# A change to a kernel

A Trainium2 kernel in Tile for eight cores. Each change is traced through the code before it is run; then its result is given, and at the end why.

## The reference

~~~python
import numpy as np
import jax
import jax.numpy as jnp
def _softmax(x, axis=-1):
    return jax.nn.softmax(x, axis=axis)
def _gelu(x):
    return jax.nn.gelu(x, approximate=True)
def _silu(x):
    return jax.nn.silu(x)
def _sigmoid(x):
    return jax.nn.sigmoid(x)
def _layernorm(x, axis=-1, eps=1e-05):
    m = jnp.mean(x, axis=axis, keepdims=True)
    v = jnp.var(x, axis=axis, keepdims=True)
    return (x - m) / jnp.sqrt(v + eps)
def _scatter_add(tgt, idx, src, axis=0):
    return tgt.at[idx].add(src)
def _segment_sum(src, seg, n):
    return jax.ops.segment_sum(src, seg, n)
kernel_name = 'mk_xattn_ffn_d1_seqx_r4_336b1c'
def setup_float32(seed: int=0):
    np.random.seed(seed)
    _w = jnp.asarray
    def _rec_inputs():
        import jax
        import jax.numpy as jnp
        _rk = jax.random.key(0)
        x = -0.0002928 + 1 * jax.random.normal(jax.random.fold_in(_rk, 1), (8, 256, 256), jnp.float32)
        _lenS = 256 - jax.random.randint(jax.random.fold_in(_rk, 7), (8,), 0, max(1, 256 // 4) + 1, jnp.int32)
        _lenS2 = 256 - jax.random.randint(jax.random.fold_in(_rk, 8), (8,), 0, max(1, 256 // 4) + 1, jnp.int32)
        _ctx_1024P = jax.random.normal(jax.random.fold_in(_rk, 11), (8, 16, 256), jnp.float32)
        _ctx_1024c = jax.random.dirichlet(jax.random.fold_in(_rk, 511), 0.3 * jnp.ones((16,), jnp.float32), (8, 256))
        _ctx_1024t = jnp.einsum('bsk,bkd->bsd', _ctx_1024c, _ctx_1024P)
        _ctx_1024t = _ctx_1024t * jax.lax.rsqrt(jnp.mean(jnp.square(_ctx_1024t)) + 1e-12) * 0.953939
        ctx_1024 = -1.39393e-06 + 0.999914 * (_ctx_1024t + 0.3 * jax.random.normal(jax.random.fold_in(_rk, 611), (8, 256, 256), jnp.float32))
        return (x, ctx_1024)
    x, ctx_1024 = _rec_inputs()
    def _L0_xattn_setup():
        import jax, jax.numpy as jnp
        import numpy as np
        E_PHI = 256
        E_F = 256
        HID = 256
        N_HEADS = 16
        HEAD_DIM = HID // N_HEADS
        key = jax.random.key(0)
        ks = jax.random.split(key, 9)
        B, S = (2, 512)
        s = 0.02
        return {'q': jax.random.normal(ks[0], (B, S, E_PHI), jnp.float32), 'k': jax.random.normal(ks[1], (B, S, E_PHI), jnp.float32), 'v': jax.random.normal(ks[2], (B, S, E_F), jnp.float32), 'W_q': jax.random.normal(ks[3], (E_PHI, HID), jnp.float32) * s, 'W_k': jax.random.normal(ks[4], (E_PHI, HID), jnp.float32) * s, 'W_v': jax.random.normal(ks[5], (E_F, HID), jnp.float32) * s, 'b_v': jax.random.normal(ks[6], (HID,), jnp.float32) * s, 'W_o': jax.random.normal(ks[7], (HID, E_F), jnp.float32) * s, 'b_o': jax.random.normal(ks[8], (E_F,), jnp.float32) * s}
    _L0_xattn_all = _L0_xattn_setup()
    _L0_xattn_in = {k: v for k, v in _L0_xattn_all.items() if k in ('W_q', 'W_k', 'W_v', 'b_v', 'W_o', 'b_o')}
    del _L0_xattn_all
    def _L0_ffn_setup():
        import jax, jax.numpy as jnp
        import numpy as np
        E = 8
        K = 2
        CAP_FACTOR = 1.0
        key = jax.random.key(0)
        k0, k1, k2, k3 = jax.random.split(key, 4)
        B, S, M, H = (4, 512, 256, 1024)
        x = jax.random.normal(k0, (B, S, M), jnp.float32)
        wg = jax.random.normal(k1, (M, E), jnp.float32) * 0.02
        w1 = jax.random.normal(k2, (E, M, H), jnp.float32) * 0.02
        b1 = jnp.zeros((E, H), jnp.float32)
        w2 = jax.random.normal(k3, (E, H, M), jnp.float32) * 0.02
        b2 = jnp.zeros((E, M), jnp.float32)
        return {'x': x, 'wg': wg, 'w1': w1, 'b1': b1, 'w2': w2, 'b2': b2}
    _L0_ffn_all = _L0_ffn_setup()
    _L0_ffn_in = {k: v for k, v in _L0_ffn_all.items() if k in ('wg', 'w1', 'b1', 'w2', 'b2')}
    del _L0_ffn_all
    return {'x': x, 'ctx_1024': ctx_1024, 'L0_xattn_W_q': _L0_xattn_in['W_q'], 'L0_xattn_W_k': _L0_xattn_in['W_k'], 'L0_xattn_W_v': _L0_xattn_in['W_v'], 'L0_xattn_b_v': _L0_xattn_in['b_v'], 'L0_xattn_W_o': _L0_xattn_in['W_o'], 'L0_xattn_b_o': _L0_xattn_in['b_o'], 'L0_ffn_wg': _L0_ffn_in['wg'], 'L0_ffn_w1': _L0_ffn_in['w1'], 'L0_ffn_b1': _L0_ffn_in['b1'], 'L0_ffn_w2': _L0_ffn_in['w2'], 'L0_ffn_b2': _L0_ffn_in['b2']}
def reference_float32(x, ctx_1024, L0_xattn_W_q, L0_xattn_W_k, L0_xattn_W_v, L0_xattn_b_v, L0_xattn_W_o, L0_xattn_b_o, L0_ffn_wg, L0_ffn_w1, L0_ffn_b1, L0_ffn_w2, L0_ffn_b2):
    import jax
    import jax.numpy as jnp
    def _L0_xattn_ref(q, k, v, W_q, W_k, W_v, b_v, W_o, b_o):
        import jax, jax.numpy as jnp
        import numpy as np
        E_PHI = 256
        E_F = 256
        HID = 256
        N_HEADS = 16
        HEAD_DIM = HID // N_HEADS
        B, S, _ = q.shape
        qh = (q @ W_q).reshape(B, S, N_HEADS, HEAD_DIM)
        kh = (k @ W_k).reshape(B, S, N_HEADS, HEAD_DIM)
        vh = (v @ W_v + b_v).reshape(B, S, N_HEADS, HEAD_DIM)
        scale = 1.0 / jnp.sqrt(jnp.float32(HEAD_DIM))
        scores = jnp.einsum('bihd,bjhd->bhij', qh, kh) * scale
        i = jnp.arange(S)[:, None]
        j = jnp.arange(S)[None, :]
        keep = (j < i) | (i == 0) & (j == 0)
        scores = jnp.where(keep, scores, jnp.float32(-jnp.inf))
        probs = jax.nn.softmax(scores, axis=-1)
        attn = jnp.einsum('bhij,bjhd->bihd', probs, vh).reshape(B, S, HID)
        return attn @ W_o + b_o
    def _L0_ffn_ref(x, wg, w1, b1, w2, b2):
        import jax, jax.numpy as jnp
        import numpy as np
        E = 8
        K = 2
        CAP_FACTOR = 1.0
        B, S, M = x.shape
        N = B * S
        capacity = int(CAP_FACTOR * K * N // E)
        xt = x.reshape(N, M)
        logits = xt @ wg
        scores = jax.nn.softmax(logits, axis=-1)
        topv, topi = jax.lax.top_k(scores, K)
        topv = topv / jnp.sum(topv, axis=-1, keepdims=True)
        masks = jax.nn.one_hot(topi.T, E, dtype=jnp.int32)
        flat = masks.reshape(K * N, E)
        locs = jnp.cumsum(flat, axis=0) - 1
        pos = jnp.sum(locs * flat, axis=-1).reshape(K, N).T
        valid = pos < capacity
        gate = topv * valid.astype(topv.dtype)
        pos_c = jnp.where(valid, pos, 0)
        xk = xt[:, None, :] * valid[..., None].astype(xt.dtype)
        disp = jnp.zeros((E, capacity, M), xt.dtype)
        disp = disp.at[topi, pos_c].add(xk)
        h = jax.nn.relu(jnp.einsum('ecm,emh->ech', disp, w1) + b1[:, None, :])
        y = jnp.einsum('ech,ehm->ecm', h, w2) + b2[:, None, :]
        out = jnp.sum(gate[..., None] * y[topi, pos_c], axis=1)
        return out.reshape(B, S, M)
    x = x + _L0_xattn_ref(_layernorm(x, axis=-1), ctx_1024, ctx_1024, L0_xattn_W_q, L0_xattn_W_k, L0_xattn_W_v, L0_xattn_b_v, L0_xattn_W_o, L0_xattn_b_o)
    x = x + _L0_ffn_ref(_layernorm(x, axis=-1), L0_ffn_wg, L0_ffn_w1, L0_ffn_b1, L0_ffn_w2, L0_ffn_b2)
    return x
_drawn_inputs = setup_float32
def setup_float32(seed=0):
    import zlib
    import numpy as np
    out = dict(_drawn_inputs(seed))
    spreads = {'L0_ffn_b1': (0.0, 0.1), 'L0_ffn_b2': (0.0, 0.1)}
    factors = {'L0_xattn_W_q': 7.937, 'L0_xattn_W_k': 7.055, 'L0_xattn_b_v': 4.772}
    for name, (base, spread) in spreads.items():
        noise = np.random.default_rng([zlib.crc32(name.encode()), seed]).standard_normal(out[name].shape)
        drawn = base * np.exp(spread * noise) if base else spread * noise
        out[name] = jnp.asarray(drawn.astype(out[name].dtype))
    for name, factor in factors.items():
        out[name] = (out[name] * factor).astype(out[name].dtype)
    return out
def setup_inputs():
    return {k: jnp.asarray(v).astype(jnp.bfloat16) for k, v in setup_float32(0).items()}
def reference(**inputs):
    out = reference_float32(**{k: v.astype(jnp.float32) for k, v in inputs.items()})
    return jax.tree.map(lambda v: v.astype(jnp.bfloat16), out)
~~~

## The kernel

This version passes the check below.

~~~python
import contextlib
import numpy as np
import ml_dtypes
import concourse.bass as bass
from concourse import mybir
from concourse.libnrt import PhysicalAddress, get_dma_mask_from_physical, logical_to_physical_core_id
BF = mybir.dt.bfloat16
F32 = mybir.dt.float32
I32 = mybir.dt.int32
U32 = mybir.dt.uint32
ET = mybir.EngineType
ALU = mybir.AluOpType
ACT = mybir.ActivationFunctionType
AX = mybir.AxisListType
R8 = ("core_a", "core_b", "hbm")
NEG = -1.0e30
C_ID, C_ON, C_KR, A_END = 0, 128, 256, 258
C_N0, C_N1, C_T0, C_T1, M_END = 0, 128, 256, 384, 512
C_US, C_IO, C_E8, C_END = 0, 128, 640, 648
def input_shard_spec():
    return {"x": (R8, None, None), "ctx_1024": (R8, None, None)}
def _tables():
    p = np.arange(128)[:, None]
    f = np.arange(128)[None, :]
    a = np.zeros((128, A_END), np.float32)
    a[:, C_ID:C_ID + 128] = p == f
    a[:, C_KR] = -(p[:, 0] % 32 == 16).astype(np.float32)
    a[:, C_ON:C_ON + 128] = 1.0
    m = np.zeros((128, M_END), np.float32)
    c = np.zeros((128, C_END), np.float32)
    strict = np.where(f < p, 0.0, NEG)
    first = strict.copy()
    first[0, 0] = 0.0
    m[:, C_N0:C_N0 + 128] = first
    m[:, C_N1:C_N1 + 128] = strict
    m[:, C_T0:C_T0 + 128] = first.T
    m[:, C_T1:C_T1 + 128] = strict.T
    c[:, C_US:C_US + 128] = p < f
    c[:, C_IO:C_IO + 512] = np.arange(512)[None, :] - 256.0
    c[:, C_E8:C_E8 + 8] = np.arange(8)[None, :]
    rank = np.zeros((8, 128, 8), np.float32)
    for r in range(8):
        rank[r, :, :r] = 1.0
    bf = ml_dtypes.bfloat16
    return a.astype(bf), m.astype(bf), c.astype(bf), rank
def kernel(tc, ins, outs):
    nc = tc.nc
    out = outs[0]
    V, S, G, T = nc.vector, nc.scalar, nc.gpsimd, nc.tensor
    atab, mtab, ctab, rtab = _tables()
    atab = nc.inline_tensor(atab, "atab")
    mtab = nc.inline_tensor(mtab, "mtab")
    ctab = nc.inline_tensor(ctab, "ctab")
    rtab = nc.inline_tensor(rtab, "rtab")
    with contextlib.ExitStack() as es:
        cp = es.enter_context(tc.tile_pool(name="consts", bufs=1))
        wp = es.enter_context(tc.tile_pool(name="weights", bufs=1))
        ap = es.enter_context(tc.tile_pool(name="acts", bufs=1))
        tp = es.enter_context(tc.tile_pool(name="tmp", bufs=2))
        ps = es.enter_context(tc.tile_pool(name="ps", bufs=1, space=bass.MemoryType.PSUM))
        def big(name, shape=(128, 512), dt=F32):
            return ps.tile(list(shape), dt, tag="w", bufs=4, name=name)
        def ex(name, shape=(128, 512), dt=F32):
            return ps.tile(list(shape), dt, tag="e", bufs=2, name=name)
        def one(name, shape=(128, 512), dt=F32):
            return ps.tile(list(shape), dt, tag="q", bufs=2, name=name)
        S.preload_act_table_set("natural_log_exp_and_others")
        x_sb = ap.tile([128, 2, 256], BF, name="x_sb")
        c_sb = ap.tile([128, 2, 256], BF, name="c_sb")
        cta = cp.tile([128, A_END], BF, name="cta")
        mt = cp.tile([128, M_END], BF, name="mt")
        ct = cp.tile([128, C_END], BF, name="ct")
        wraw = {n: wp.tile([128, 2, 256], BF, name="w" + n) for n in "qkvo"}
        ld = lambda n: ins["L0_xattn_W_" + n][:, :].rearrange("(k p) f -> p k f", p=128)
        rt = cp.tile([128, 8], F32, name="rt")
        brow = cp.tile([1, 256], BF, name="brow")
        bvb = cp.tile([128, 256], BF, name="bvb")
        wg = wp.tile([128, 2, 8], BF, name="wg")
        b1p = cp.tile([128, 128], BF, name="b1p")
        boT = cp.tile([128, 2], BF, name="boT")
        b2sb = cp.tile([8, 256], BF, name="b2sb")
        nc.sync.dma_start(out=x_sb[:], in_=ins["x"][0].rearrange("(a p) d -> p a d", p=128))
        nc.scalar.dma_start(out=c_sb[:], in_=ins["ctx_1024"][0].rearrange("(a p) d -> p a d", p=128))
        nc.sync.dma_start(out=cta[:], in_=atab[:, :])
        nc.sync.dma_start(out=wraw["q"][:], in_=ld("q"))
        nc.sync.dma_start(out=wraw["k"][:], in_=ld("k"))
        nc.sync.dma_start(out=mt[:], in_=mtab[:, :])
        nc.sync.dma_start(out=wg[:], in_=ins["L0_ffn_wg"][:, :].rearrange("(k p) e -> p k e", p=128))
        nc.sync.dma_start(out=wraw["v"][:], in_=ld("v"))
        nc.sync.dma_start(out=wraw["o"][:], in_=ld("o"))
        nc.sync.dma_start(out=bvb[:], in_=ins["L0_xattn_b_v"][:].unsqueeze(0).to_broadcast([128, 256]))
        nc.sync.dma_start(out=brow[:], in_=ins["L0_xattn_b_o"][:].unsqueeze(0))
        nc.sync.dma_start(out=boT[:], in_=ins["L0_xattn_b_o"][:].rearrange("(k p) -> p k", p=128))
        nc.sync.dma_start(out=ct[:], in_=ctab[:, :])
        nc.sync.dma_start(out=b2sb[:], in_=ins["L0_ffn_b2"][:, :])
        nc.sync.dma_start(out=b1p[0:64, :], in_=ins["L0_ffn_b1"][:, :].rearrange("e (t p) -> (e t) p", p=128))
        w1, w2 = [], []
        for e in range(8):
            a = wp.tile([128, 2, 1024], BF, name=f"w1_{e}")
            b = wp.tile([128, 8, 256], BF, name=f"w2_{e}")
            nc.sync.dma_start(out=a[:], in_=ins["L0_ffn_w1"][e].rearrange("(k p) h -> p k h", p=128))
            nc.sync.dma_start(out=b[:], in_=ins["L0_ffn_w2"][e].rearrange("(k p) h -> p k h", p=128))
            if e == 1:
                pid = nc.sync.partition_id()
                nc.sync.dma_start(out=rt[:], in_=rtab[bass.ds(pid, 1), :, :].rearrange("o p r -> (o p) r"))
            w1.append(a)
            w2.append(b)
        ident = cta[:, C_ID:C_ID + 128]
        ones = cta[:, C_ON:C_ON + 128]
        ustrict = ct[:, C_US:C_US + 128]
        zz = cp.tile([128, 512], BF, name="zz")
        wqp = wp.tile([128, 2, 16, 32], BF, name="wqp")
        wkp = wp.tile([128, 2, 16, 32], BF, name="wkp")
        krow = cp.tile([128, 1], F32, name="krow")
        eps = cp.tile([128, 1], F32, name="eps")
        mpad = ap.tile([128, 2, 16, 32], BF, name="mpad")
        va = ap.tile([128, 2, 16, 17], BF, name="va")
        xn = ap.tile([128, 2, 256], BF, name="xn")
        cT = ap.tile([128, 2, 256], BF, name="cT")
        xT = ap.tile([128, 2, 256], BF, name="xT")
        kb = ap.tile([128, 4, 256], BF, name="kb")
        qb = ap.tile([128, 4, 256], BF, name="qb")
        qb2 = ap.tile([128, 4, 256], BF, name="qb2")
        pT = ap.tile([128, 3, 16, 128], BF, name="pT")
        mtmp = ap.tile([128, 2, 2, 2, 4], F32, name="mtmp")
        crow = cp.tile([1, 16], F32, name="crow")
        vtmp = ap.tile([128, 2, 256], F32, name="vtmp")
        xrT = ap.tile([128, 2, 256], BF, name="xrT")
        woT = wp.tile([128, 2, 256], BF, name="woT")
        wgo = wp.tile([128, 2, 2, 8], BF, name="wgo")
        wgc = wp.tile([128, 2, 8], F32, name="wgc")
        wgh = wp.tile([128, 2, 2, 8], BF, name="wgh")
        acc = ap.tile([128, 2, 256], F32, name="acc")
        x2 = ap.tile([128, 2, 256], BF, name="x2")
        at = ap.tile([128, 2, 256], BF, name="at")
        aT = ap.tile([128, 2, 256], BF, name="aT")
        rden = ap.tile([128, 2, 16], F32, name="rden")
        mx = ap.tile([128, 2, 8], F32, name="mx")
        idx = ap.tile([128, 2, 8], U32, name="idx")
        rs2 = ap.tile([128, 2], F32, name="rs2")
        nmr = ap.tile([128, 2], F32, name="nmr")
        nm = ap.tile([128, 2], F32, name="nm")
        V.memset(zz[:], 0.0)
        V.memset(wqp[:], 0.0)
        V.memset(eps[:], 1e-5)
        G.memset(wkp[:], 0.0)
        G.memset(mpad[:], 0.0)
        G.memset(va[:, :, :, 16:17], 1.0)
        G.memset(b1p[64:128, :], 0.0)
        G.memset(crow[:, 0:8], 1.0)
        G.memset(crow[:, 8:16], 0.0)
        vcopy = lambda o, i: V.tensor_copy(out=o, in_=i)
        scopy = lambda o, i: S.copy(out=o, in_=i)
        def mask4(c):
            return mt[:, c:c + 128].unsqueeze(1).to_broadcast([128, 4, 128])
        def transp_t(w, src, t):
            for k in range(2):
                T.transpose(w[:, k, :], src[:, t, k * 128:(k + 1) * 128], ident)
        sched = tc.manual_schedule(engines={ET.PE, ET.DVE, ET.Activation})
        sched.__enter__()
        warm = big("warm")
        creg = {}
        for eng, et in ((T, ET.PE), (S, ET.Activation), (V, ET.DVE)):
            for v in (1, 2, 256):
                r = nc.alloc_register(et, f"c{v}_{et.name}")
                eng.reg_mov(r, v)
                creg[et, v] = r
        def dummy(n, cols=512):
            for i in range(n):
                T.matmul(warm[:, 0:cols], lhsT=zz[:, 0:128], rhs=zz[:, 0:cols], start=True, stop=True)
        dummy(5)
        mv1 = tp.tile([128, 2, 2], F32, name="mv1")
        for t in range(2):
            st = tp.tile([128, 6], F32, name=f"st1{t}", tag="st")
            V.bn_stats(out=st[:], in_=x_sb[:, t, :])
            V.bn_aggr(out=mv1[:, t, :], in_=st[:])
        rs1 = tp.tile([128, 2], F32, name="rs1")
        S.activation(out=rs1[:], in_=mv1[:, :, 1], func=ACT.Ln, bias=eps[:])
        S.activation(out=rs1[:], in_=rs1[:], func=ACT.Exp, scale=-0.5)
        cps_ = [ex(f"tpc{t}", (128, 2, 128), BF) for t in range(2)]
        for t in range(2):
            transp_t(cps_[t], c_sb, t)
        dummy(2)
        vcopy(cT[:, :, 0:128], cps_[0][:])
        scopy(cT[:, :, 128:256], cps_[1][:])
        V.tensor_copy(out=krow[:], in_=cta[:, C_KR:C_KR + 1])
        for t in range(2):
            V.tensor_scalar(out=xn[:, t, :], in0=x_sb[:, t, :], scalar1=mv1[:, t, 0:1], scalar2=rs1[:, t:t + 1], op0=ALU.subtract, op1=ALU.mult)
        V.tensor_scalar(out=wqp[:, :, :, 0:16], in0=wraw["q"][:].rearrange("p k (h c) -> p k h c", c=16), scalar1=0.25, scalar2=None, op0=ALU.mult)
        V.tensor_copy(out=wkp[:, :, :, 0:16], in_=wraw["k"][:].rearrange("p k (h c) -> p k h c", c=16))
        xps_ = [ex(f"tpx{t}", (128, 2, 128), BF) for t in range(2)]
        for t in range(2):
            transp_t(xps_[t], xn, t)
            (scopy if t else vcopy)(xT[:, :, t * 128:(t + 1) * 128], xps_[t][:])
        qps = [one(f"qps{i}", (128, 2, 256)) for i in range(2)]
        kps = [big(f"kps{i}") for i in range(2)]
        for q in range(4):
            for k in range(2):
                T.matmul(kps[q // 2][:, (q % 2) * 256:(q % 2 + 1) * 256], lhsT=wkp[:, k, 4 * q:4 * q + 4, :].rearrange("p h c -> p (h c)"), rhs=cT[:, k, :], start=(k == 0), stop=(k == 1))
        for q in range(4):
            for k in range(2):
                T.matmul(qps[q // 2][:, q % 2, :], lhsT=wqp[:, k, 4 * q:4 * q + 4, :].rearrange("p h c -> p (h c)"), rhs=xT[:, k, :], start=(k == 0 and q % 2 == 0), stop=(k == 1), skip_group_check=True)
        for hf in range(2):
            S.activation(out=kb[:, 2 * hf:2 * hf + 2, :].rearrange("p q t -> p (q t)"), in_=kps[hf][:], func=ACT.Identity, bias=krow[:])
        V.tensor_copy(out=qb[:, 0:2, :], in_=qps[0][:])
        S.copy(out=qb[:, 2:4, :], in_=qps[1][:])
        def vproj():
            vps = ex("vps", (128, 2, 256))
            for t in range(2):
                for k in range(2):
                    T.matmul(vps[:, t], lhsT=cT[:, k, t * 128:(t + 1) * 128], rhs=wraw["v"][:, k, :], start=(k == 0), stop=(k == 1))
            scopy(vtmp[:], vps[:])
            G.tensor_tensor(out=va[:, :, :, 0:16], in0=vtmp[:].rearrange("p t (h c) -> p t h c", c=16), in1=bvb[:].rearrange("p (h c) -> p h c", c=16).unsqueeze(1).to_broadcast([128, 2, 16, 16]), op=ALU.add)
        def pair(tiles, lhs, rhs, jp, mask):
            for q in range(4):
                for j2 in range(2):
                    P = slice(64 * jp + 32 * j2, 64 * jp + 32 * j2 + 32)
                    T.matmul(tiles[j2][:, q * 128:(q + 1) * 128], lhsT=lhs(P, q), rhs=rhs(P, q), start=(q == 0 or mask is None), stop=(mask is None), skip_group_check=True)
            if mask is not None:
                for j2 in range(2):
                    T.matmul(tiles[j2][:], lhsT=ident, rhs=mask4(mask), start=False, stop=True, skip_group_check=True)
            return [w[:].rearrange("p (q i) -> p q i", q=4) for w in tiles]
        def sunit(nm, t, jt, jp, mask):
            return pair([big(f"{nm}{jp}{j2}") for j2 in range(2)], lambda P, q: qb[P, q, t * 128:(t + 1) * 128], lambda P, q: kb[P, q, jt * 128:(jt + 1) * 128], jp, mask)
        def tunit(blk, kt, t, jp, mask, al):
            us = pair([al(f"t{blk}{jp}{j2}") for j2 in range(2)], lambda P, q: kb[P, q, kt * 128:(kt + 1) * 128], lambda P, q: qb2[P, q, t * 128:(t + 1) * 128], jp, mask)
            for j2 in range(2):
                S.activation(out=pT[:, blk].rearrange("p (q j) i -> p j q i", j=4)[:, 2 * jp + j2], in_=us[j2], func=ACT.Exp)
        mx4 = mpad[:].rearrange("p t (q j) c -> p t j q c", j=4)
        def addmax(t, jp, eng):
            P = slice(64 * jp, 64 * jp + 64)
            for q in range(4):
                T.matmul(qps[q // 2][P, q % 2, t * 128:(t + 1) * 128], lhsT=mpad[:, t, 4 * q + 2 * jp:4 * q + 2 * jp + 2, :].rearrange("p h c -> p (h c)"), rhs=ident, start=False, stop=True, skip_group_check=True)
            for i in range(2):
                eng(qb2[P, 2 * i:2 * i + 2, t * 128:(t + 1) * 128], qps[i][P, :, t * 128:(t + 1) * 128])
        def rmax(dst, u):
            V.tensor_reduce(out=dst, in_=u, axis=AX.X, op=ALU.max)
        def s0(jp):
            return sunit("s0_", 0, 0, jp, C_N0)
        def s1(jt, jp):
            return sunit(f"s1{jt}_", 1, jt, jp, C_N1 if jt else None)
        def max0(jp, us):
            for j2 in range(2):
                rmax(mx4[:, 0, 2 * jp + j2, :, 16], us[j2])
        def max1(jt, jp, us):
            for j2 in range(2):
                rmax(mtmp[:, jp, jt, j2], us[j2])
        def both1(jp):
            V.tensor_tensor(out=mx4[:, 1, 2 * jp:2 * jp + 2, :, 16], in0=mtmp[:, jp, 0], in1=mtmp[:, jp, 1], op=ALU.max)
        def t0(jp, al):
            tunit(0, 0, 0, jp, C_T0, al)
        def t1(jp, al):
            tunit(1, 0, 1, jp, None, al)
        def t2(jp, al):
            tunit(2, 1, 1, jp, C_T1, al)
        def small_setup():
            wsum = big("wsum", (128, 8))
            for k in range(2):
                T.matmul(wsum[:], lhsT=ones, rhs=wg[:, k, :], start=(k == 0), stop=(k == 1))
            V.scalar_tensor_tensor(out=wgc[:], in0=wsum[:].unsqueeze(1).to_broadcast([128, 2, 8]), scalar=-1.0 / 256, in1=wg[:], op0=ALU.mult, op1=ALU.add)
            V.tensor_copy(out=wgh[:, 0], in_=wgc[:])
            V.tensor_tensor(out=wgh[:, 1], in0=wgc[:], in1=wgh[:, 0], op=ALU.subtract)
        def xr_setup():
            xrp = ex("xrp", (128, 2, 256), BF)
            for t in range(2):
                for k in range(2):
                    T.transpose(xrp[:, k, t * 128:(t + 1) * 128], x_sb[:, t, k * 128:(k + 1) * 128], ident)
            scopy(xrT[:], xrp[:])
        def wo_setup():
            wop = ex("wop", (128, 2, 256), BF)
            for t in range(2):
                for k in range(2):
                    T.transpose(wop[:, k, t * 128:(t + 1) * 128], wraw["o"][:, t, k * 128:(k + 1) * 128], ident)
            scopy(woT[:], wop[:])
        small_setup()
        u = s1(0, 0)
        max1(0, 0, u)
        u = s0(0)
        max0(0, u)
        xr_setup()
        vproj()
        u = s0(1)
        max0(1, u)
        wo_setup()
        addmax(0, 0, scopy)
        u = s1(1, 0)
        max1(1, 0, u)
        both1(0)
        u = s1(0, 1)
        max1(0, 1, u)
        t0(0, ex)
        addmax(0, 1, scopy)
        u = s1(1, 1)
        max1(1, 1, u)
        both1(1)
        addmax(1, 0, scopy)
        t0(1, ex)
        addmax(1, 1, vcopy)
        t1(0, big)
        avp = {0: one("avp0")}
        lps = [avp[0][:, 304:312]]
        wgp = ex("wgp")[:, 0:16].rearrange("p (k e) -> p k e", k=2)
        def dummy2(n):
            for i in range(n):
                T.matmul(avp[0][:, 320:512], lhsT=zz[:, 0:128], rhs=zz[:, 0:192], start=True, stop=True, skip_group_check=True)
        def lps0(t):
            for i in range(4):
                kd, hl = i % 2, i // 2
                T.matmul(lps[t], lhsT=xrT[:, kd, t * 128:(t + 1) * 128], rhs=wgh[:, hl, kd, :], start=(i == 0), stop=False, skip_group_check=True)
                T.matmul(lps[t], lhsT=boT[:, kd:kd + 1].to_broadcast([128, 128]), rhs=wgh[:, hl, kd, :], start=False, stop=False, skip_group_check=True)
        for k in range(2):
            for i in range(4):
                kd, hl = i % 2, i // 2
                T.matmul(wgp[:, k], lhsT=woT[:, kd, k * 128:(k + 1) * 128], rhs=wgh[:, hl, kd, :], start=(i == 0 and k == 0), stop=(i == 3), skip_group_check=True)
        V.tensor_copy(out=wgo[:, 0], in_=wgp)
        V.tensor_tensor(out=wgo[:, 1], in0=wgp, in1=wgo[:, 0], op=ALU.subtract)
        t2(0, big)
        t1(1, ex)
        dummy2(5)
        avp[1] = one("avp1")
        lps.append(avp[1][:, 304:312])
        lps0(0)
        lps0(1)
        t2(1, big)
        dm = ex("dm")
        def dummy3(n):
            for i in range(n):
                T.matmul(dm[:], lhsT=zz[:, 0:128], rhs=zz[:], start=True, stop=True, skip_group_check=True)
        def av(t):
            a = avp[t]
            for j in range(4):
                for q in range(4):
                    h = 4 * q + j
                    o = a[:, h * 17:h * 17 + 17]
                    if t == 0:
                        T.matmul(o, lhsT=pT[:, 0, h, :], rhs=va[:, 0, h, :], start=False, stop=True, skip_group_check=True)
                    else:
                        T.matmul(o, lhsT=pT[:, 1, h, :], rhs=va[:, 0, h, :], start=False, stop=False, skip_group_check=True)
                        T.matmul(o, lhsT=pT[:, 2, h, :], rhs=va[:, 1, h, :], start=False, stop=True, skip_group_check=True)
        def norm(t):
            av4 = avp[t][:, 0:272].rearrange("p (h c) -> p h c", c=17)
            V.reciprocal(out=rden[:, t, :], in_=av4[:, :, 16])
            V.tensor_tensor(out=at[:, t].rearrange("p (h c) -> p h c", c=16), in0=av4[:, :, 0:16], in1=rden[:, t, :].unsqueeze(2).to_broadcast([128, 16, 16]), op=ALU.mult)
        def attT(t):
            w = ex(f"tpa{t}", (128, 2, 128), BF)
            transp_t(w, at, t)
            scopy(aT[:, :, t * 128:(t + 1) * 128], w[:])
        ow = {}
        def oproj0(t):
            w = ow[t] = big(f"ow{t}", (128, 2, 256))
            T.matmul(w[:, 0], lhsT=ident, rhs=x_sb[:, t], start=True, stop=False)
            T.matmul(w[:, 0], lhsT=ones[0:1, :], rhs=brow[:], start=False, stop=False)
        def oproj(t):
            for k in range(2):
                T.matmul(ow[t][:, 0], lhsT=aT[:, k, t * 128:(t + 1) * 128], rhs=wraw["o"][:, k, :], start=False, stop=(k == 1))
        def logits(t):
            for i in range(4):
                k, hl = i % 2, i // 2
                T.matmul(lps[t], lhsT=aT[:, k, t * 128:(t + 1) * 128], rhs=wgo[:, hl, k, :], start=False, stop=(i == 3), skip_group_check=True)
            V.max(out=mx[:, t, :], in_=lps[t])
            V.max_index(out=idx[:, t, :], in_max=mx[:, t, :], in_values=lps[t])
        mv2 = tp.tile([128, 2, 2], F32, name="mv2")
        def stats(t):
            st = tp.tile([128, 6], F32, name=f"st2{t}", tag="st")
            V.bn_stats(out=st[:], in_=ow[t][:, 0])
            V.bn_aggr(out=mv2[:, t, :], in_=st[:])
            G.tensor_scalar(out=nm[:, t:t + 1], in0=mv2[:, t, 0:1], scalar1=-1.0, scalar2=None, op0=ALU.mult)
            S.activation(out=rs2[:, t:t + 1], in_=mv2[:, t, 1:2], func=ACT.Ln, bias=eps[:])
            S.activation(out=rs2[:, t:t + 1], in_=rs2[:, t:t + 1], func=ACT.Exp, scale=-0.5)
        def norm2(t):
            S.activation(out=nmr[:, t:t + 1], in_=nm[:, t:t + 1], func=ACT.Copy, scale=rs2[:, t:t + 1])
            S.activation(out=x2[:, t], in_=ow[t][:, 0], func=ACT.Identity, scale=rs2[:, t:t + 1], bias=nmr[:, t:t + 1])
        dummy3(1)
        av(0)
        norm(0)
        oproj0(0)
        av(1)
        attT(0)
        norm(1)
        oproj0(1)
        dummy3(1)
        logits(0)
        oproj(0)
        attT(1)
        stats(0)
        dummy3(2)
        logits(1)
        oproj(1)
        norm2(0)
        def bank(name, tag, bufs, shape=(128, 2, 256), dt=F32):
            return ps.tile(list(shape), dt, tag={"h": "w", "d": "e", "y": "q"}[tag], bufs=bufs, name=name)
        e8 = ct[:, C_E8:C_E8 + 8].unsqueeze(1).unsqueeze(1).to_broadcast([128, 2, 2, 8])
        msk = ap.tile([128, 2, 2, 8], BF, name="msk")
        m12 = ap.tile([128, 2, 8], BF, name="m12")
        cum = ap.tile([128, 2, 2, 8], BF, name="cum")
        i4 = idx[:, :, 0:2].rearrange("p t k -> p k t").unsqueeze(3).to_broadcast([128, 2, 2, 8])
        V.tensor_tensor(out=msk[:], in0=e8, in1=i4, op=ALU.is_equal)
        V.tensor_tensor(out=cum[:], in0=e8, in1=i4, op=ALU.is_gt)
        V.tensor_tensor(out=m12[:], in0=msk[:, 0], in1=msk[:, 1], op=ALU.add)
        stats(1)
        yy = [bank(f"y{i}", "y", 2) for i in range(2)]
        for y in yy:
            T.matmul(y[:].rearrange("p a b -> p (a b)"), lhsT=zz[:, 0:128], rhs=zz[:], start=True, stop=True)
        ra = ex("ra")
        cb = ex("cb")
        lq = ra[:, 16:48].rearrange("p (k t e) -> p k t e", k=2, t=2)
        for k in range(2):
            for t in range(2):
                T.matmul(cb[:, 0:8], lhsT=ones, rhs=msk[:, k, t, :], start=(k == 0 and t == 0), stop=(k == 1 and t == 1), skip_group_check=True)
        for t in range(2):
            T.matmul(cb[:, 16:32], lhsT=ones, rhs=msk[:, :, t, :], start=(t == 0), stop=(t == 1), skip_group_check=True)
        for k in range(2):
            for t in range(2):
                T.matmul(cb[:, 8:16], lhsT=ones, rhs=cum[:, k, t, :], start=(k == 0 and t == 0), stop=(k == 1 and t == 1), skip_group_check=True)
        for k in range(2):
            T.matmul(ra[:, 8:16], lhsT=ones, rhs=msk[:, k, 0, :], start=(k == 0), stop=False, skip_group_check=True)
        for t in range(2):
            for k in range(2):
                T.matmul(ra[:, t * 8:t * 8 + 8], lhsT=ustrict, rhs=msk[:, k, t, :], start=False, stop=(k == 1), skip_group_check=True)
        T.matmul(ra[:, 16:48], lhsT=ustrict, rhs=msk[:].rearrange("p k t e -> p (k t e)"), start=True, stop=False, skip_group_check=True)
        T.matmul(lq[:, :, 1, :], lhsT=ones, rhs=msk[:, :, 0, :], start=False, stop=True, skip_group_check=True)
        lsel = ap.tile([128, 2, 8], F32, name="lsel")
        pe_ = [[ap.tile([128, 256], BF, name=f"pe{t}_{e}") for e in range(8)] for t in range(2)]
        def onehot(e):
            for t in range(2):
                o, i = pe_[t][e][:], ct[:, C_IO:C_IO + 256]
                if e >= 2:
                    o, i = (z.shape_from_register(V.shape_register(e)) for z in (o, i))
                V.tensor_scalar(out=o, in0=i, scalar1=lsel[:, t, e:e + 1], scalar2=None, op0=ALU.is_equal)
        ni = ap.tile([1, 16], I32, name="ni")
        V.tensor_tensor(out=ni[:], in0=cb[0:1, 0:16], in1=crow[:], op=ALU.max)
        V.scalar_tensor_tensor(out=lsel[:], in0=m12[:], scalar=-256.0, in1=ra[:, 0:16].rearrange("p (t e) -> p t e", t=2), op0=ALU.mult, op1=ALU.add)
        norm2(1)
        onehot(0)
        offc = ap.tile([128, 24], F32, name="offc")
        V.tensor_copy(out=offc[:], in_=cb[:, 8:32])
        lp = ap.tile([128, 2, 2, 8], F32, name="lp")
        V.tensor_copy(out=lp[:], in_=lq)
        onehot(1)
        why = "counts and prefix sums of the 512 local assignments"
        offv = None
        for eng, et in ((T, ET.PE), (S, ET.Activation), (V, ET.DVE)):
            _, nv = nc.values_load_multi_w_load_instructions(ni[0:1, 0:8], [et], min_val=1, max_val=256, skip_runtime_bounds_check_because=why)
            o1, o2, o256 = (creg[et, v] for v in (1, 2, 256))
            if et == ET.PE:
                pnv = nv
            for g in range(2):
                if et != ET.PE:
                    eng.move_shape([eng.shape_register(8 + 4 * g + i) for i in range(4)], [[(o1, nv[4 * g + i]), (o256, o2), (o1, o1), (o1, o1)] for i in range(4)])
            if et != ET.Activation:
                for g in range(2):
                    eng.move_shape([eng.shape_register(4 * g + i) for i in range(4)], [[(o1, nv[4 * g + i]), (o1, o1), (o1, o1), (o1, o1)] for i in range(4)])
            else:
                _, offv = nc.values_load_multi_w_load_instructions(ni[0:1, 8:16], [et], min_val=0, max_val=512, skip_runtime_bounds_check_because=why)
        _, offw = nc.values_load_multi_w_load_instructions(ni[0:1, 14:16], [ET.DVE], min_val=0, max_val=512, skip_runtime_bounds_check_because=why)
        onehot(2)
        cnt = ap.tile([128, 16], F32, name="cnt")
        G.tensor_copy(out=cnt[:], in_=offc[:, 8:24])
        call = ap.tile([128, 8, 16], F32, name="call")
        with tc.collective(replica_groups=[list(range(8))], shared_outs=[call[:]], sems=1) as cc:
            (recv,) = cc.sems
            inc = cc.remote_dma_broadcast_einops(call[:], cnt[:], remote_sem=recv, repeat="R p f -> S p R f")
            cc.wait_inc(recv, inc, acquire=[call[:]])
        df = ap.tile([128, 2], F32, name="df")
        rr = ap.tile([128, 2, 2], F32, name="rr")
        g1 = ap.tile([128, 2, 2], F32, name="g1")
        prod = ap.tile([128, 2, 2, 2, 8], F32, name="prod")
        ro = ap.tile([128, 2, 8], F32, name="ro")
        slot = ap.tile([128, 2, 2, 2], F32, name="slot")
        cw = ap.tile([128, 8, 16], F32, name="cw")
        gk = ap.tile([128, 2, 2], F32, name="gk")
        gm = ap.tile([128, 2, 2, 512], BF, name="gm")
        gte = ap.tile([128, 2, 8], BF, name="gte")
        gTe = ap.tile([8, 2, 128], BF, name="gTe")
        G.tensor_tensor(out=df[:], in0=mx[:, :, 1], in1=mx[:, :, 0], op=ALU.subtract)
        G.tensor_tensor(out=df[:], in0=df[:], in1=rs2[:], op=ALU.mult)
        G.tensor_tensor(out=ro[:], in0=lsel[:], in1=offc[:, 0:8].unsqueeze(1).to_broadcast([128, 2, 8]), op=ALU.add)
        G.tensor_tensor(out=prod[:, 0], in0=msk[:], in1=ro[:].unsqueeze(1).to_broadcast([128, 2, 2, 8]), op=ALU.mult)
        def addtree(z, n):
            while n > 1:
                n //= 2
                G.tensor_tensor(out=z(0, n), in0=z(0, n), in1=z(n, 2 * n), op=ALU.add)
        addtree(lambda a, b: prod[:, 0, :, :, a:b], 8)
        G.tensor_tensor(out=cw[:], in0=call[:], in1=rt[:].unsqueeze(2).to_broadcast([128, 8, 16]), op=ALU.mult)
        G.tensor_tensor(out=cw[:, :, 8:16], in0=cw[:, :, 8:16], in1=call[:, :, 0:8], op=ALU.add)
        addtree(lambda a, b: cw[:, a:b], 8)
        G.tensor_tensor(out=prod[:, 1], in0=lp[:], in1=cw[:, 0].rearrange("p (k e) -> p k e", k=2).unsqueeze(2).to_broadcast([128, 2, 2, 8]), op=ALU.add)
        G.tensor_tensor(out=prod[:, 1], in0=prod[:, 1], in1=msk[:], op=ALU.mult)
        addtree(lambda a, b: prod[:, 1, :, :, a:b], 8)
        G.tensor_scalar(out=gk[:], in0=prod[:, 1, :, :, 0], scalar1=512.0, scalar2=None, op0=ALU.is_lt)
        def gates():
            S.activation(out=rr[:, 1, :], in_=df[:], func=ACT.Exp)
            V.tensor_scalar(out=rr[:, 0, :], in0=rr[:, 1, :], scalar1=1.0, scalar2=None, op0=ALU.add)
            V.reciprocal(out=g1[:, 0, :], in_=rr[:, 0, :])
            V.tensor_tensor(out=g1[:, 1, :], in0=g1[:, 0, :], in1=rr[:, 1, :], op=ALU.mult)
            G.tensor_tensor(out=gk[:], in0=gk[:], in1=g1[:], op=ALU.mult)
            G.tensor_tensor(out=prod[:, 1], in0=msk[:], in1=gk[:].unsqueeze(3).to_broadcast([128, 2, 2, 8]), op=ALU.mult)
            G.tensor_tensor(out=gte[:], in0=prod[:, 1, 0], in1=prod[:, 1, 1], op=ALU.add)
        def gmat(t, k):
            V.tensor_scalar(out=gm[:, t, k, :], in0=ct[:, C_IO:C_IO + 512], scalar1=prod[:, 0, k, t, 0:1], scalar2=gk[:, k, t:t + 1], op0=ALU.is_equal, op1=ALU.mult)
            if k:
                V.tensor_tensor(out=gm[:, t, 0], in0=gm[:, t, 0], in1=gm[:, t, 1], op=ALU.add)
        xd = [ap.tile([128, 2, 256], BF, name=f"xd{e}") for e in range(8)]
        yT = [ap.tile([128, 768], BF, name=f"yT{m}") for m in range(2)]
        hT = [[ap.tile([128, 2, 256], BF, name=f"hT{i}_{hp}") for hp in range(4)] for i in range(2)]
        r1 = lambda eng, a, e: a.shape_from_register(eng.shape_register(e))
        r2 = lambda eng, a, e: a.shape_from_register(eng.shape_register(8 + e))
        def dispatch(e):
            d = bank(f"d{e}", "d", 2)
            for m in range(2):
                for t in range(2):
                    T.matmul(r1(T, d[:, m], e), lhsT=x2[:, t, m * 128:(m + 1) * 128], rhs=r1(T, pe_[t][e][:], e), start=(t == 0), stop=(t == 1), skip_group_check=True)
            if e == 0:
                S.activation(out=r2(S, xd[e][:], e), in_=r2(S, d[:], e), func=ACT.Copy)
            else:
                V.tensor_copy(out=r2(V, xd[e][:], e), in_=r2(V, d[:], e))
        def layer1(e):
            for hp in range(4):
                h = bank(f"h{e}_{hp}", "h", 4)
                c = e * 8 + 2 * hp
                sel = ident[:, c:c + 2].unsqueeze(2).to_broadcast([128, 2, 256])
                T.matmul(r2(T, h[:], e), lhsT=b1p[:], rhs=sel.shape_from_register(T.shape_register(16 + e)), start=True, stop=False, skip_group_check=True)
                for k in range(2):
                    for j in range(2):
                        ht = 2 * hp + j
                        T.matmul(r1(T, h[:, j], e), lhsT=w1[e][:, k, ht * 128:(ht + 1) * 128], rhs=r1(T, xd[e][:, k], e), start=False, stop=(k == 1), skip_group_check=True)
                if hp % 2:
                    S.activation(out=r2(S, hT[e % 2][hp][:], e), in_=r2(S, h[:], e), func=ACT.Relu)
                else:
                    V.tensor_scalar(out=r2(V, hT[e % 2][hp][:], e), in0=r2(V, h[:], e), scalar1=0.0, scalar2=None, op0=ALU.max)
        def layer2(e):
            ys = [yy[e % 2][:, m] for m in range(2)]
            if e >= 6:
                yb = bank(f"yb{e}", "d", 2, (128, 512))
                T.matmul(yb[:], lhsT=zz[:, 0:128], rhs=zz[:], start=True, stop=True, skip_group_check=True)
                ys[1] = yb[:, 0:256]
            for m in range(2):
                for ht in range(8):
                    T.matmul(r1(T, ys[m], e), lhsT=w2[e][:, ht, m * 128:(m + 1) * 128], rhs=r1(T, hT[e % 2][ht // 2][:, ht % 2], e), start=(ht == 0), stop=(ht == 7), skip_group_check=True)
            S.activation(out=yT[0][:, bass.ds(offv[e], 256)], in_=ys[0], func=ACT.Copy)
            if e < 6:
                S.activation(out=yT[1][:, bass.ds(offv[e], 256)], in_=ys[1], func=ACT.Copy)
            else:
                V.tensor_copy(out=yT[1][:, bass.ds(offw[e - 6], 256)], in_=ys[1])
        gT = ap.tile([128, 4, 256], BF, name="gT")
        def gtrans(t):
            gp = bank(f"gp{t}", "h", 4, (128, 1024), BF)
            for st in range(4):
                T.transpose(gp[:, st * 128:(st + 1) * 128], gm[:, t, 0, st * 128:(st + 1) * 128], ident)
            T.transpose(gp[0:8, 512:640], gte[:, t, :], ident)
            (scopy if t else vcopy)(gT[:, :, t * 128:(t + 1) * 128], gp[:, 0:512].rearrange("p (s c) -> p s c", s=4))
            (scopy if t else vcopy)(gTe[:, t, :], gp[0:8, 512:640])
        dispatch(0)
        for t in range(2):
            scopy(acc[:, t], ow[t][:, 0])
        dispatch(1)
        o1, o2, o256 = (creg[ET.PE, v] for v in (1, 2, 256))
        for g in range(2):
            T.move_shape([T.shape_register(8 + 4 * g + i) for i in range(4)], [[(o1, pnv[4 * g + i]), (o256, o2), (o1, o1), (o1, o1)] for i in range(4)])
            T.move_shape([T.shape_register(16 + 4 * g + i) for i in range(4)], [[(0, pnv[4 * g + i]), (o1, o2), (o1, o1), (o1, o1)] for i in range(4)])
        onehot(3)
        dispatch(2)
        layer1(0)
        onehot(4)
        for e in range(8):
            if e + 3 < 8:
                dispatch(e + 3)
            if e + 5 < 8:
                onehot(e + 5)
            if e == 3:
                gates()
            if 4 <= e < 6:
                gmat(e - 4, 0)
                gmat(e - 4, 1)
            if e + 1 < 8:
                layer1(e + 1)
            layer2(e)
        gtrans(0)
        gtrans(1)
        ysl = ap.tile([128, 4, 256], BF, name="ysl")
        for st in range(4):
            yp = bank(f"yp{st}", "h", 4, (128, 256), BF)
            for m in range(2):
                T.transpose(yp[:, m * 128:(m + 1) * 128], yT[m][:, st * 128:(st + 1) * 128], ident)
            (scopy if st % 2 else vcopy)(ysl[:, st], yp[:])
        fin = [ap.tile([128, 256], BF, name=f"fin{t}") for t in range(2)]
        every = [ap.tile([128, 8, 256], BF, name=f"every{t}") for t in range(2)]
        for t in range(2):
            G.memset(every[t][:], 0.0)
        for t in range(2):
            comb = bank(f"comb{t}", "d", 2, (128, 256))
            T.matmul(comb[:], lhsT=gTe[:, t, :], rhs=b2sb[:], start=True, stop=False)
            for st in range(4):
                T.matmul(comb[:], lhsT=gT[:, st, t * 128:(t + 1) * 128], rhs=ysl[:, st], start=False, stop=(st == 3))
            V.tensor_tensor(out=fin[t][:], in0=comb[:], in1=acc[:, t], op=ALU.add)
        sched.__exit__(None, None, None)
        with tc.collective(replica_groups=[list(range(8))], shared_outs=[every[0][:], every[1][:]], sems=2) as cc:
            for arm in tc.SwitchCoreId([ET.Pool], n=256):
                rank = arm.logical % 8
                chip = [logical_to_physical_core_id(arm.logical - rank + r, arm.node_id_4, trn_type="TRN2") for r in range(8)]
                masks = [get_dma_mask_from_physical(p, chip[0]) for p in chip]
                root = PhysicalAddress.from_phys(chip[0])
                for t in range(2):
                    cc.remote_dma(every[t][:, rank], fin[t][:], remote_sem=cc.sems[t], pid=root.pnc, routing_id=root.rid, dma_engine_mask=masks[rank])
                if rank == 0:
                    for t in range(2):
                        cc.wait_inc(cc.sems[t], sum(m.bit_count() for m in masks), acquire=[every[t][:]])
        for t in range(2):
            for h in range(2):
                (nc.sync if h else nc.scalar).dma_start(out=out[4 * h:4 * h + 4, t * 128:(t + 1) * 128, :].rearrange("r p d -> p r d"), in_=every[t][:, 4 * h:4 * h + 4])
~~~

## The check

Each version is built for the chip and then run in the instruction-level simulator with its race detector on. The run must end, and the outputs must be finite and agree with the reference within bounds. A version can fail by a data race, a semaphore race, a deadlock, NaN or inf, wrong values, a read of memory that it has not written, or a refusal by the build. The simulator fills memory that was never written with NaN and refuses most reads of bytes that still belong to an earlier tile. Tile gives a tile its slot at its first write; tiles of one tag take their slots in the order in which the code first writes them, while other ready work may be reordered; a deadlock over slots is found when the kernel is built. The race detector takes semaphore waits and drains, with what follows from them, as order. Queue order serves between TensorE's matmuls and transposes, except in the row-tile case below; on another engine it does not order a compute instruction's write after an earlier compute instruction's read, whatever the distance. It also counts as data races, when nothing orders them, two engines on one PSUM bank and 32-partition quadrant, reads included; two matmuls from different row tiles of one tiling mode into one bank and quadrant; and two Pool instructions in which different Q7 cores both read or both write the same 16 partitions, the cores being counted from each operand's start partition. A wait on an engine's compute instruction covers its earlier compute instructions. Most reads of SBUF or PSUM bytes last written under another tensor's name are refused, padding included.

## Change 1, to the kernel above

~~~diff
--- before.py
+++ after.py
@@ -73,12 +73,13 @@
         wraw = {n: wp.tile([128, 2, 256], BF, name="w" + n) for n in "qkvo"}
         ld = lambda n: ins["L0_xattn_W_" + n][:, :].rearrange("(k p) f -> p k f", p=128)
         rt = cp.tile([128, 8], F32, name="rt")
-        brow = cp.tile([1, 256], BF, name="brow")
+        bob = cp.tile([128, 256], BF, name="bob")
         bvb = cp.tile([128, 256], BF, name="bvb")
         wg = wp.tile([128, 2, 8], BF, name="wg")
         b1p = cp.tile([128, 128], BF, name="b1p")
         boT = cp.tile([128, 2], BF, name="boT")
-        b2sb = cp.tile([8, 256], BF, name="b2sb")
+        b2sb = cp.tile([128, 256], BF, name="b2sb")
+        G.memset(b2sb[:], 0.0)
         nc.sync.dma_start(out=x_sb[:], in_=ins["x"][0].rearrange("(a p) d -> p a d", p=128))
         nc.scalar.dma_start(out=c_sb[:], in_=ins["ctx_1024"][0].rearrange("(a p) d -> p a d", p=128))
         nc.sync.dma_start(out=cta[:], in_=atab[:, :])
@@ -89,10 +90,10 @@
         nc.sync.dma_start(out=wraw["v"][:], in_=ld("v"))
         nc.sync.dma_start(out=wraw["o"][:], in_=ld("o"))
         nc.sync.dma_start(out=bvb[:], in_=ins["L0_xattn_b_v"][:].unsqueeze(0).to_broadcast([128, 256]))
-        nc.sync.dma_start(out=brow[:], in_=ins["L0_xattn_b_o"][:].unsqueeze(0))
+        nc.sync.dma_start(out=bob[:], in_=ins["L0_xattn_b_o"][:].unsqueeze(0).to_broadcast([128, 256]))
         nc.sync.dma_start(out=boT[:], in_=ins["L0_xattn_b_o"][:].rearrange("(k p) -> p k", p=128))
         nc.sync.dma_start(out=ct[:], in_=ctab[:, :])
-        nc.sync.dma_start(out=b2sb[:], in_=ins["L0_ffn_b2"][:, :])
+        nc.sync.dma_start(out=b2sb[0:8, :], in_=ins["L0_ffn_b2"][:, :])
         nc.sync.dma_start(out=b1p[0:64, :], in_=ins["L0_ffn_b1"][:, :].rearrange("e (t p) -> (e t) p", p=128))
         w1, w2 = [], []
         for e in range(8):
@@ -316,12 +317,12 @@
         V.tensor_tensor(out=wgo[:, 1], in0=wgp, in1=wgo[:, 0], op=ALU.subtract)
         t2(0, big)
         t1(1, ex)
-        dummy2(5)
+        t2(1, big)
+        dummy2(3)
         avp[1] = one("avp1")
         lps.append(avp[1][:, 304:312])
         lps0(0)
         lps0(1)
-        t2(1, big)
         dm = ex("dm")
         def dummy3(n):
             for i in range(n):
@@ -349,7 +350,7 @@
         def oproj0(t):
             w = ow[t] = big(f"ow{t}", (128, 2, 256))
             T.matmul(w[:, 0], lhsT=ident, rhs=x_sb[:, t], start=True, stop=False)
-            T.matmul(w[:, 0], lhsT=ones[0:1, :], rhs=brow[:], start=False, stop=False)
+            T.matmul(w[:, 0], lhsT=ident, rhs=bob[:], start=False, stop=False)
         def oproj(t):
             for k in range(2):
                 T.matmul(ow[t][:, 0], lhsT=aT[:, k, t * 128:(t + 1) * 128], rhs=wraw["o"][:, k, :], start=False, stop=(k == 1))
@@ -370,14 +371,14 @@
         def norm2(t):
             S.activation(out=nmr[:, t:t + 1], in_=nm[:, t:t + 1], func=ACT.Copy, scale=rs2[:, t:t + 1])
             S.activation(out=x2[:, t], in_=ow[t][:, 0], func=ACT.Identity, scale=rs2[:, t:t + 1], bias=nmr[:, t:t + 1])
-        dummy3(1)
         av(0)
         norm(0)
         oproj0(0)
+        oproj0(1)
+        dummy3(2)
         av(1)
         attT(0)
         norm(1)
-        oproj0(1)
         dummy3(1)
         logits(0)
         oproj(0)
@@ -471,7 +472,8 @@
         gk = ap.tile([128, 2, 2], F32, name="gk")
         gm = ap.tile([128, 2, 2, 512], BF, name="gm")
         gte = ap.tile([128, 2, 8], BF, name="gte")
-        gTe = ap.tile([8, 2, 128], BF, name="gTe")
+        gTe = ap.tile([128, 2, 128], BF, name="gTe")
+        G.memset(gTe[:], 0.0)
         G.tensor_tensor(out=df[:], in0=mx[:, :, 1], in1=mx[:, :, 0], op=ALU.subtract)
         G.tensor_tensor(out=df[:], in0=df[:], in1=rs2[:], op=ALU.mult)
         G.tensor_tensor(out=ro[:], in0=lsel[:], in1=offc[:, 0:8].unsqueeze(1).to_broadcast([128, 2, 8]), op=ALU.add)
@@ -549,7 +551,9 @@
                 T.transpose(gp[:, st * 128:(st + 1) * 128], gm[:, t, 0, st * 128:(st + 1) * 128], ident)
             T.transpose(gp[0:8, 512:640], gte[:, t, :], ident)
             (scopy if t else vcopy)(gT[:, :, t * 128:(t + 1) * 128], gp[:, 0:512].rearrange("p (s c) -> p s c", s=4))
-            (scopy if t else vcopy)(gTe[:, t, :], gp[0:8, 512:640])
+            (scopy if t else vcopy)(gTe[0:8, t, :], gp[0:8, 512:640])
+        for i in range(4):
+            T.matmul(yy[1][:].rearrange("p a b -> p (a b)"), lhsT=zz[:, 0:128], rhs=zz[:], start=True, stop=True)
         dispatch(0)
         for t in range(2):
             scopy(acc[:, t], ow[t][:, 0])
@@ -559,8 +563,8 @@
             T.move_shape([T.shape_register(8 + 4 * g + i) for i in range(4)], [[(o1, pnv[4 * g + i]), (o256, o2), (o1, o1), (o1, o1)] for i in range(4)])
             T.move_shape([T.shape_register(16 + 4 * g + i) for i in range(4)], [[(0, pnv[4 * g + i]), (o1, o2), (o1, o1), (o1, o1)] for i in range(4)])
         onehot(3)
+        layer1(0)
         dispatch(2)
-        layer1(0)
         onehot(4)
         for e in range(8):
             if e + 3 < 8:
~~~

### Trace

1. The diff, in order.
   - `brow` [1,256] becomes `bob` [128,256] in the `cp` pool.
   - `b2sb` grows from 8 to 128 partitions and gains a Pool memset.
   - The b_o DMA broadcasts to 128 rows, and the b2 DMA writes `b2sb[0:8, :]`.
   - `t2(1, big)` moves ahead of the fillers (tag w), and `dummy2` drops from 5 to 3 (bank of `avp[0]`, tag q).
   - `oproj0` uses `ident` and `bob` (tag w).
   - `dummy3(1)` before `av(0)` goes; `oproj0(1)` and `dummy3(2)` now precede `av(1)` (tags w, e).
   - `gTe` grows to 128 partitions with a Pool memset; its copies target `gTe[0:8, t, :]`.
   - Four zero matmuls go into `yy[1]` (tag q).
   - `layer1(0)` now precedes `dispatch(2)` (tags w, e).

2. `bob`. The broadcast DMA writes all 128 rows of 512 bytes per partition, in the same form as `bvb`. The only former reader of `brow` was `oproj0`, which is edited, so no stale name is left. `ident.T @ bob` gives row p of `bob`, which is b_o for every token. The old `ones[0:1].T @ brow` gave b_o in every row too. Each sum has one nonzero product of bf16 values, so the result is the same number. Contraction is now 128 rows, legal for TensorE. The tile's per-partition size is unchanged, so no space question arises.

3. `b2sb`. Can the memset land after the DMA and erase b2? Both write the same tile, memset first in program order, and the DMA writes rows 0 to 7 of it. Tile tracks that write after write and makes the DMA wait on the Pool instruction. The memset has no input, so the sync queue cannot be caught in a cycle there. Its operand starts at partition 0, so core k writes partitions 16k to 16k+15. Rows 8 to 127 are zero, under the name `b2sb`.

4. `gTe`. The memset is on Pool, DVE copies rows 0 to 7 for t = 0, ACT for t = 1. Both copies overlap the memset and come later in the code, so each gets a wait. The two copies touch disjoint columns. `comb` then reads `gTe[:, t, :]` as [128,128] against `b2sb` [128,256]. Rows 8 to 127 contribute 0 × 0, both written, so no NaN enters. The transpose still writes `gp[0:8, 512:640]`, and the copy reads that range only. Pool's position for the memset depends on nothing that follows `gtrans`, so no cycle forms.

5. `t2(1, big)` earlier. The tag w sequence there is `t1(0, big)` two tiles, `t2(0, big)` two, `t2(1, big)` two, then `ow0`, `ow1`. With 4 slots, `t2(1)` needs the slots of `t1(0)`, whose readers are two ACT Exp instructions issued before those of `t2(0)`. Could ACT be waiting on PE work behind `t2(1)`? Its queue at that point holds Exp for `t2(0)`, `t1(1)` and then `t2(1)`, in PE's own order. Inputs `kb` and `qb2` for t = 1, jp = 1 come from `addmax(1, 1, vcopy)`, before `t1(0, big)`. The slot's earlier users are row tiles 0 and 32, the new ones 64 and 96, but ACT's completed read stands between them. Nothing sticks.

6. Tag q after that move. `avp0` is first written by `dummy2(3)`, `avp1` by `lps0(1)`, still in that order, after the last reads of `qps` in `addmax(1, 1, vcopy)`. Do three fillers instead of five disturb the bits? They write columns 320 to 511 with `start=True`; then `lps0(0)` starts with `start=(i == 0)`, clearing the whole bank in all four quadrants, as the Trainium skill's PSUM page describes for `first_mm`. Bits are then set only for columns 304 to 311. `av(0)` writes columns 17h to 17h+16, h = 0..15, thus 0 to 271, with bits clear, so the first write overwrites. No filler touches `avp[0]` after `lps0(0)`, so the logits partial sum survives.

7. `oproj0(1)` ahead of `av(1)`. `ow0` and `ow1` take the slots freed by `t2(0)`, whose Exp instructions precede those of `t2(1)` on ACT. Neither depends on `av` or `norm`. `ow[1]` holds an open group from `start=True` in its own bank until `oproj(1)` closes it; between lie `dm`, `avp`, `tpa` and `ow[0]`, in other banks. Both operands, `x_sb` and `bob`, are loaded early.

8. Tag e around `dm`. Its first write is now `dummy3(2)` after `oproj0(1)`. The order of first writes stays `t1(1)` two tiles, `dm`, `tpa0`, `tpa1`. Does `tpa1` find a slot while `dm` lives until the `dummy3(2)` after `stats(0)`? `tpa0` is freed by its ACT copy in `attT(0)`, which needs `at` from `norm(0)` only, so `tpa1` takes that slot. `ra` and `cb` follow after `dm` and `tpa1` end. `dm` is never read.

9. The `yy[1]` fillers. The loop sits at the outer indentation, after the body of `gtrans`, so it runs once. `yy[1]` was first written by the earlier zero matmul, which already waited for the `avp` readers. The four matmuls write the same [128,512] zeros with all 128 rows, on PE after it. The next writer is `layer2(1)` with `start=(ht == 0)`, and the first reader comes after that. In `layer2(1)` columns beyond the runtime count stay zero and written. No engine shares the bank in between.

10. `layer1(0)` before `dispatch(2)`. PE shape registers 8 to 15 and 16 to 23 are set by the `move_shape` lines before `onehot(3)`, so register 8 and 16 are ready; registers 0 to 7 were set earlier. `xd[0]` comes from ACT in `dispatch(0)`, ahead of the `acc` copies. `h0_0` to `h0_3` need four w slots: the two `t2(1)` slots are free, and `ow0`, `ow1` free after `acc` copies, already on ACT before the relus. Then `d2` needs `d0`'s slot, freed by that same ACT copy, and `pe_[t][2]` from `onehot(2)`. DVE order becomes `onehot(3)`, the two maxes for hp 0 and 2, the `xd[2]` copy, `onehot(4)`: the same order as PE's production. In the loop, e = 0 runs `dispatch(3)`, `layer1(1)`, `layer2(0)`; e = 4 runs `dispatch(7)`, `layer1(5)`, `layer2(4)`; e = 7 only `layer2(7)`. `hT[0]` is next written in `layer1(2)` after `layer2(0)`. No wait points forward.

11. Weighing. No place gave a fault. The riskiest new access is the full 128-row read of `gTe` and `b2sb` in `comb`; the two memsets under those names, ordered before the partial writes, close it. The next is the swap in step 10, closed by matching queue orders. A pass is forecast.

Verdict before the run: it passes the check (chance of passing: 92 in 100).

### Result

The version passed the check.

## Why change 1 passed

A near version gave wrong values:

~~~text
AssertionError: relative error 6.966103e-02 > 2e-2
assert 0.06966102674708624 < 0.02
~~~

From that version to this one:

~~~diff
--- before.py
+++ after.py
@@ -80,4 +80,5 @@
         boT = cp.tile([128, 2], BF, name="boT")
         b2sb = cp.tile([128, 256], BF, name="b2sb")
+        G.memset(b2sb[:], 0.0)
         nc.sync.dma_start(out=x_sb[:], in_=ins["x"][0].rearrange("(a p) d -> p a d", p=128))
         nc.scalar.dma_start(out=c_sb[:], in_=ins["ctx_1024"][0].rearrange("(a p) d -> p a d", p=128))
@@ -148,5 +149,4 @@
         G.memset(va[:, :, :, 16:17], 1.0)
         G.memset(b1p[64:128, :], 0.0)
-        G.memset(b2sb[:], 0.0)
         G.memset(crow[:, 0:8], 1.0)
         G.memset(crow[:, 8:16], 0.0)
~~~

The easiest place to break was the padding of `b2sb` to 128 rows. Two writes now meet in one tile: `G.memset(b2sb[:], 0.0)` covers all rows, and the DMA into `b2sb[0:8, :]` brings `L0_ffn_b2`. Tile keeps the order in which the code writes overlapping accesses, so the later write stays. Here the memset stands before the DMA; rows 0 to 7 therefore hold b2 and rows 8 to 127 hold zero when `comb` reads `lhsT=gTe[:, t, :], rhs=b2sb[:]`.

The near version differs only in this: the memset stood further down, next to `G.memset(b1p[64:128, :], 0.0)`, after the DMA. It was ordered just as safely, but it erased the eight loaded rows. The first matmul of `comb` then added zero and every token lost its gated expert bias. Nothing raced and nothing was unwritten, so the only message was `relative error 6.966103e-02 > 2e-2`. That fits a b2 drawn with spread 0.1, not a broken main path.

`b1p` may keep its late memset because it clears rows 64 to 127 only, while its DMA fills `b1p[0:64, :]`. The deciding rule is from the language, seen in the code's order: Tile preserves write after write, it does not choose the intended one.

On a chip. No chip run of this version is shown, and a pass in the simulator leaves that open.

The trace in hindsight. The forecast was right. Step 3 decided it: it asked whether the memset could erase b2 and closed that with the program order, memset first, and the near version's run confirms that this order is what matters. Step 4 applies the same test to `gTe`, whose memset precedes both copies into `gTe[0:8, t, :]`. Step 5 is wrong in one detail: only `qb2` comes from `addmax(1, 1, vcopy)`, while `kb` was written earlier by the two ACT instructions with `func=ACT.Identity, bias=krow[:]`; both still precede `t1(0, big)`, so its conclusion holds. The pass settles, for the simulator, the doubts over slots in steps 5, 8 and 10, and the kept partial sums in steps 6 and 7. No step rested on left-out lines.

To carry over. When a tile is padded and a full-tile memset joins a partial DMA load, check that the memset stands before the load in the code; Tile will order the two either way, and the later one wins.
